# Fifth PSUM bank for the long-convolution units, small loads moved to the sync queue, and a reordered hand-over from the mixer to the shared experts

A Trainium2 kernel in raw Bass, reviewed for correctness before it was run.

## The reference

~~~python
import numpy as np
import jax
import jax.numpy as jnp
def _softmax(x, axis=-1):
    return jax.nn.softmax(x, axis=axis)
def _gelu(x):
    return jax.nn.gelu(x, approximate=True)
def _silu(x):
    return jax.nn.silu(x)
def _sigmoid(x):
    return jax.nn.sigmoid(x)
def _layernorm(x, axis=-1, eps=1e-05):
    m = jnp.mean(x, axis=axis, keepdims=True)
    v = jnp.var(x, axis=axis, keepdims=True)
    return (x - m) / jnp.sqrt(v + eps)
def _scatter_add(tgt, idx, src, axis=0):
    return tgt.at[idx].add(src)
def _segment_sum(src, seg, n):
    return jax.ops.segment_sum(src, seg, n)
kernel_name = 'mk_flamingo_gated_d1_seqx_r8_5dbd93'
def setup_inputs(seed: int=0):
    np.random.seed(seed)
    _w = jnp.asarray
    def _rec_inputs():
        import jax
        import jax.numpy as jnp
        _rk = jax.random.key(seed)
        x = 0.0003765 + 1 * jax.random.normal(jax.random.fold_in(_rk, 1), (8, 128, 256), jnp.float32)
        _lenS = 128 - jax.random.randint(jax.random.fold_in(_rk, 7), (8,), 0, max(1, 128 // 4) + 1, jnp.int32)
        _lenS2 = 128 - jax.random.randint(jax.random.fold_in(_rk, 8), (8,), 0, max(1, 128 // 4) + 1, jnp.int32)
        _ctx_2048P = jax.random.normal(jax.random.fold_in(_rk, 11), (8, 16, 256), jnp.float32)
        _ctx_2048c = jax.random.dirichlet(jax.random.fold_in(_rk, 511), 0.3 * jnp.ones((16,), jnp.float32), (8, 128))
        _ctx_2048t = jnp.einsum('bsk,bkd->bsd', _ctx_2048c, _ctx_2048P)
        _ctx_2048t = _ctx_2048t * jax.lax.rsqrt(jnp.mean(jnp.square(_ctx_2048t)) + 1e-12) * 0.953939
        ctx_2048 = -0.000292821 + 1.00034 * (_ctx_2048t + 0.3 * jax.random.normal(jax.random.fold_in(_rk, 611), (8, 128, 256), jnp.float32))
        _g = jax.random.normal(jax.random.fold_in(_rk, 9001), (2, 1), jnp.float32)
        _g = jnp.sign(_g) * jnp.maximum(jnp.abs(_g), 1.0) + (_g == 0) * 1.0
        g_xattn = _g[0]
        g_ffn = _g[1]
        return (x, ctx_2048, g_xattn, g_ffn)
    x, ctx_2048, g_xattn, g_ffn = _rec_inputs()
    def _L0_xattn_setup():
        import jax, jax.numpy as jnp
        import numpy as np
        key = jax.random.key(seed)
        k1, k2, k3, k4, k5 = jax.random.split(key, 5)
        B, D_MODEL, L = (2, 128, 256)
        HEAD_DIM = 8
        H = D_MODEL // HEAD_DIM
        return {'k': jax.random.normal(k1, (B, D_MODEL, L), dtype=jnp.float32), 'v': jax.random.normal(k2, (B, D_MODEL, L), dtype=jnp.float32), 'q': jax.random.normal(k3, (B, D_MODEL, L), dtype=jnp.float32), 'ssm_kernel': jax.random.normal(k4, (H, L), dtype=jnp.float32), 'D': jax.random.normal(k5, (H,), dtype=jnp.float32), 'head_dim': HEAD_DIM}
    _L0_xattn_all = _L0_xattn_setup()
    _L0_xattn_in = {k: v for k, v in _L0_xattn_all.items() if k in ('ssm_kernel', 'D')}
    del _L0_xattn_all
    def _L0_ffn_setup():
        import jax, jax.numpy as jnp
        import numpy as np
        B, S, H = (2, 256, 256)
        E, K, F = (32, 4, 176)
        FS = 704
        EPS = 1e-06
        CAP = 128
        key = jax.random.key(seed)
        ks = jax.random.split(key, 10)
        s = 0.02
        return {'hidden_states': jax.random.normal(ks[0], (B, S, H), jnp.float32), 'w_norm': 1.0 + 0.02 * jax.random.normal(ks[1], (H,), jnp.float32), 'w_router': s * jax.random.normal(ks[2], (H, E), jnp.float32), 'w_gate': s * jax.random.normal(ks[3], (E, H, F), jnp.float32), 'w_up': s * jax.random.normal(ks[4], (E, H, F), jnp.float32), 'w_down': s * jax.random.normal(ks[5], (E, F, H), jnp.float32), 'sw_gate': s * jax.random.normal(ks[6], (H, FS), jnp.float32), 'sw_up': s * jax.random.normal(ks[7], (H, FS), jnp.float32), 'sw_down': s * jax.random.normal(ks[8], (FS, H), jnp.float32), 'w_shared_gate': s * jax.random.normal(ks[9], (H, 1), jnp.float32)}
    _L0_ffn_all = _L0_ffn_setup()
    _L0_ffn_in = {k: v for k, v in _L0_ffn_all.items() if k in ('w_norm', 'w_router', 'w_gate', 'w_up', 'w_down', 'sw_gate', 'sw_up', 'sw_down', 'w_shared_gate')}
    del _L0_ffn_all
    return {'x': x, 'ctx_2048': ctx_2048, 'g_xattn': g_xattn, 'g_ffn': g_ffn, 'L0_xattn_ssm_kernel': _L0_xattn_in['ssm_kernel'], 'L0_xattn_D': _L0_xattn_in['D'], 'L0_ffn_w_norm': _L0_ffn_in['w_norm'], 'L0_ffn_w_router': _L0_ffn_in['w_router'], 'L0_ffn_w_gate': _L0_ffn_in['w_gate'], 'L0_ffn_w_up': _L0_ffn_in['w_up'], 'L0_ffn_w_down': _L0_ffn_in['w_down'], 'L0_ffn_sw_gate': _L0_ffn_in['sw_gate'], 'L0_ffn_sw_up': _L0_ffn_in['sw_up'], 'L0_ffn_sw_down': _L0_ffn_in['sw_down'], 'L0_ffn_w_shared_gate': _L0_ffn_in['w_shared_gate']}
def reference(x, ctx_2048, g_xattn, g_ffn, L0_xattn_ssm_kernel, L0_xattn_D, L0_ffn_w_norm, L0_ffn_w_router, L0_ffn_w_gate, L0_ffn_w_up, L0_ffn_w_down, L0_ffn_sw_gate, L0_ffn_sw_up, L0_ffn_sw_down, L0_ffn_w_shared_gate):
    import jax
    import jax.numpy as jnp
    def _L0_xattn_ref(k, v, q, ssm_kernel, D, head_dim):
        import jax, jax.numpy as jnp
        import numpy as np
        B, HD, L = k.shape
        H = HD // head_dim
        fft_size = 2 * L
        k_ = k.reshape(B, H, head_dim, L)
        v_ = v.reshape(B, H, head_dim, L)
        q_ = q.reshape(B, H, head_dim, L)
        kv = jnp.einsum('bhil,bhjl->bijhl', k_, v_)
        kv_f = jnp.fft.rfft(kv, n=fft_size)
        kernel_f = jnp.fft.rfft(ssm_kernel, n=fft_size)
        y = jnp.fft.irfft(kv_f * kernel_f, n=fft_size)[..., :L]
        out = y + kv * D[None, None, None, :, None]
        out = jnp.einsum('bijhl,bhil->bjhl', out, q_)
        out = jnp.transpose(out, (0, 2, 1, 3)).reshape(B, H * head_dim, L)
        return out.astype(k.dtype)
    def _L0_ffn_ref(hidden_states, w_norm, w_router, w_gate, w_up, w_down, sw_gate, sw_up, sw_down, w_shared_gate):
        import jax, jax.numpy as jnp
        import numpy as np
        B, S, H = (2, 256, 256)
        E, K, F = (32, 4, 176)
        FS = 704
        EPS = 1e-06
        CAP = 128
        inp = hidden_states
        xf = inp.astype(jnp.float32)
        var = jnp.mean(xf * xf, axis=-1, keepdims=True)
        x = (w_norm * (xf * jax.lax.rsqrt(var + EPS))).astype(inp.dtype)
        Bq, Sq, Hq = x.shape
        x = x.reshape(-1, Hq)
        T = Bq * Sq
        logits = x @ w_router
        probs = jax.nn.softmax(logits.astype(jnp.float32), axis=-1)
        w_topk, sel = jax.lax.top_k(probs, K)
        w_topk = w_topk.astype(x.dtype)
        flat_e = sel.reshape(-1)
        order = jnp.argsort(flat_e)
        sorted_e = flat_e[order]
        counts = jnp.zeros((E,), jnp.int32).at[flat_e].add(1)
        starts = jnp.cumsum(counts) - counts
        pos = jnp.arange(T * K) - starts[sorted_e]
        tok = order // K
        valid = pos < CAP
        dest = jnp.where(valid, pos, CAP)
        buf = jnp.zeros((E, CAP + 1, Hq), x.dtype).at[sorted_e, dest].set(x[tok])
        buf = buf[:, :CAP]
        g = jnp.einsum('ech,ehf->ecf', buf, w_gate)
        u = jnp.einsum('ech,ehf->ecf', buf, w_up)
        y = jnp.einsum('ecf,efh->ech', jax.nn.silu(g) * u, w_down)
        wv = w_topk.reshape(-1)[order] * valid.astype(x.dtype)
        gath = y[sorted_e, jnp.minimum(pos, CAP - 1)]
        out = jnp.zeros((T, Hq), x.dtype).at[tok].add(gath * wv[:, None])
        sh = jax.nn.silu(x @ sw_gate) * (x @ sw_up) @ sw_down
        sh = jax.nn.sigmoid(x @ w_shared_gate) * sh
        out = out + sh
        return inp + out.reshape(Bq, Sq, Hq)
    x = x + jnp.tanh(g_xattn[0]) * _L0_xattn_ref(ctx_2048, ctx_2048, _layernorm(x, axis=-1), L0_xattn_ssm_kernel, L0_xattn_D, 8)
    x = x + jnp.tanh(g_ffn[0]) * _L0_ffn_ref(_layernorm(x, axis=-1), L0_ffn_w_norm, L0_ffn_w_router, L0_ffn_w_gate, L0_ffn_w_up, L0_ffn_w_down, L0_ffn_sw_gate, L0_ffn_sw_up, L0_ffn_sw_down, L0_ffn_w_shared_gate)
    return x
_drawn_inputs = setup_inputs
def setup_inputs(seed=0):
    import zlib
    import numpy as np
    out = dict(_drawn_inputs(seed))
    spreads = {}
    factors = {'L0_ffn_w_norm': 8.0,
     'L0_ffn_w_router': 8.0,
     'L0_ffn_w_gate': 8.0,
     'L0_ffn_w_up': 8.0,
     'L0_ffn_w_down': 8.0,
     'L0_ffn_sw_gate': 8.0,
     'L0_ffn_sw_up': 8.0,
     'L0_ffn_sw_down': 8.0,
     'L0_ffn_w_shared_gate': 8.0}
    for name, (base, spread) in spreads.items():
        noise = np.random.default_rng([zlib.crc32(name.encode()), seed]).standard_normal(out[name].shape)
        drawn = base * np.exp(spread * noise) if base else spread * noise
        out[name] = jnp.asarray(drawn.astype(out[name].dtype))
    for name, factor in factors.items():
        out[name] = (out[name] * factor).astype(out[name].dtype)
    return out
~~~

## The kernel before

This version passed the check below.

Parts that the change does not touch are left out, as marked.

~~~python
import concourse.bass as bass
from concourse import mybir
from contextlib import ExitStack
F32, F32R, BF16, I32, U32 = mybir.dt.float32, mybir.dt.float32r, mybir.dt.bfloat16, mybir.dt.int32, mybir.dt.uint32
ALU, ACT, AX = mybir.AluOpType, mybir.ActivationFunctionType, mybir.AxisListType
def build(nc, x, ctx, g_xattn, g_ffn, ker, skip, w_norm, w_router, w_gate, w_up, w_down, sw_gate, sw_up,
          sw_down, w_sgate, out, filt_dram, slots_dram, yexp_dram):
    B, P, L = x.shape
    NHEAD = ker.shape[0]
    HD = P // NHEAD
    E, D, F = w_gate.shape
    FS = sw_gate.shape[1]
    TOPK, CAP = 4, 128
    EPS_LN, EPS_RMS = 1e-5, 1e-6
    GB = 2
    G = B // GB
    NB = L // P
    GC = NHEAD * GB * HD
    QH = 4
    UNITS = NB * NHEAD // QH
    HALF = F // 2
    NS = FS // F
    NR = E + 1
    RW, RX = 4, 2
    UN = 2 * RW
    FIRST = 6
    FILL = 2
    ZROWS = E * CAP // P
    SKIP_ROW = 8192.0
    with ExitStack() as es:
        sb = lambda name, shape, dt=F32: es.enter_context(nc.sbuf_tensor(name, shape, dt))
        sem = lambda name: es.enter_context(nc.semaphore(name))
        bank = [es.enter_context(nc.psum_tensor(f"bank{i}", [P, 512], F32)) for i in range(8)]
# ... lines 34 to 101 left out
        def sems(names):
            return [sem(n) for n in names.split()]
        in_filt, in_gates, in_small, in_shared, filt_out, slots_zeroed, rows_put, out_done = sems(
            "in_filt in_gates in_small in_shared filt_out slots_zeroed rows_put out_done")
        in_ctx = [sem(f"in_ctx{g}") for g in range(G)]
        in_x = [sem(f"in_x{g}") for g in range(G)]
        in_toep = [sem(f"in_toep{i}") for i in range(NHEAD // QH)]
        in_w = [sem(f"in_w{i}") for i in range(RW)]
        in_xe = [sem(f"in_xe{i}") for i in range(RX)]
# ... lines 111 to 113 left out
            "pool_step consts filt_ready tanh_ready gate_ready wr_ready split_hi split_lo")
        dve_step, ve_ready, sd_ready, rq_ready, rev_ready, q_ready, t_in, t_out = sems(
            "dve_step ve_ready sd_ready rq_ready rev_ready q_ready t_in t_out")
        kv_ready, kv0_ready, unit_done, unit_read, oT_ready, oT_out = sems("kv_ready kv0_ready unit_done unit_read oT_ready oT_out")
        rv_ask, rv_got, norm_ready, gain_ready, z_ready, base_ready, xnT_out, xnT_ready, logits_done, arg_ready, ex_ready = sems(
            "rv_ask rv_got norm_ready gain_ready z_ready base_ready xnT_out xnT_ready logits_done arg_ready ex_ready")
        chosen_ready, rank_done, route_ready = sems("chosen_ready rank_done route_ready")
        xt_done, xt_ready, gu_done, silu_done, a_ready, at_done, at_ready, dn_done, y_ready = sems(
            "xt_done xt_ready gu_done silu_done a_ready at_done at_ready dn_done y_ready")
        xs_hi_ready, xs_ready, sgu_done, ssilu_done, sa_ready, sat_done, sat_hi, sat_ready, sdn_done, sy_read = sems(
            "xs_hi_ready xs_ready sgu_done ssilu_done sa_ready sat_done sat_hi sat_ready sdn_done sy_read")
        added, tile_ready = sems("added tile_ready")
        B_OUT = bank[2]
        B_XT = bank[7]
        B_LOG = B_RANK = bank[3]
        unit_bank = [bank[0], bank[1], bank[4], bank[5]]
        NUB = len(unit_bank)
        prep_bank = lambda g, n: bank[2 + 4 * (g % 2) + n]
        def after(eng, semaphore, count, least):
            if not isinstance(count, int) or count >= least:
                eng.wait_ge(semaphore, count)
        block = es.enter_context(nc.Block())
        def w_load(eng, pair, slot):
            two = lambda w: w.rearrange("(n e) r f -> n e r f", e=2)[bass.ds(pair, 1)].rearrange(
                "n e (p c) f -> p (n e) (c f)", c=2)
            eng.dma_start(wgu[:, 2 * slot:2 * slot + 2, 0].rearrange("p e c f -> p e (c f)"), two(w_gate)).then_inc(in_w[slot], 16)
            eng.dma_start(wgu[:, 2 * slot:2 * slot + 2, 1].rearrange("p e c f -> p e (c f)"), two(w_up)).then_inc(in_w[slot], 16)
            eng.dma_start(wdn[:, 2 * slot:2 * slot + 2].rearrange("p e c f -> p e (c f)"), two(w_down)).then_inc(in_w[slot], 16)
        pair_rows = lambda t, pair: t.rearrange("(n e c) d -> n c e d", e=2, c=CAP)[bass.ds(pair, 1)].rearrange(
            "n c e d -> c (n e) d")
        @block.sync
        def _(sp):
            grp = lambda t, g: t[GB * g:GB * (g + 1)].rearrange("b p n -> p b n")
            sp.dma_start(filt_pad[:, P:], ker).then_inc(in_filt, 16)
            sp.dma_start(ctx_sb[:, 0:GB], grp(ctx, 0)).then_inc(in_ctx[0], 16)
            sp.dma_start(x_sb[:, 0:GB], grp(x, 0)).then_inc(in_x[0], 16)
            sp.wait_ge(filt_ready, 1)
            sp.dma_start(filt_dram, filt_pad[:]).then_inc(filt_out, 16)
            sp.dma_start(ctx_sb[:, GB:2 * GB], grp(ctx, 1)).then_inc(in_ctx[1], 16)
            sp.dma_start(x_sb[:, GB:2 * GB], grp(x, 1)).then_inc(in_x[1], 16)
            sp.wait_ge(filt_out, 16)
            for n in range(NHEAD // QH):
                sp.dma_start(toep[:, n * QH:(n + 1) * QH], bass.AP(
                    tensor=filt_dram.tensor, offset=1 + n * QH * (P + L), ap=[[1, P], [P + L, QH], [1, L]])).then_inc(in_toep[n], 16)
                if n < G - 2:
                    sp.dma_start(ctx_sb[:, GB * (n + 2):GB * (n + 3)], grp(ctx, n + 2)).then_inc(in_ctx[n + 2], 16)
                    sp.dma_start(x_sb[:, GB * (n + 2):GB * (n + 3)], grp(x, n + 2)).then_inc(in_x[n + 2], 16)
            sp.dma_start(sgu_raw[:, 0].rearrange("p c f -> p (c f)"), sw_gate.rearrange("(p c) f -> p (c f)", c=2)).then_inc(in_shared, 16)
            sp.dma_start(sgu_raw[:, 1].rearrange("p c f -> p (c f)"), sw_up.rearrange("(p c) f -> p (c f)", c=2)).then_inc(in_shared, 16)
            sp.dma_start(sdn_raw.rearrange("p s c d -> p s (c d)"), sw_down.rearrange("(s p c) d -> p s (c d)", s=NS, c=2)).then_inc(in_shared, 16)
            sp.wait_ge(pool_step, 3)
            sp.dma_start(slots_dram.rearrange("(p r) d -> p r d", r=ZROWS),
                         zeros[:].unsqueeze(1).broadcast_to((P, ZROWS, D))).then_inc(slots_zeroed, 16)
            sp.wait_ge(split_lo, 2)
            for pair in range(RW):
                w_load(sp, pair, pair)
            sp.wait_ge(rows_put, 16 * B * TOPK)
            def load_rows(pair, slot):
                sp.dma_start(xe[:, 2 * slot:2 * slot + 2], pair_rows(slots_dram, pair)).then_inc(in_xe[slot], 16)
            for pair in range(RX):
                load_rows(pair, pair)
            def pair_step(t, u, load_x=True, load_w=True, store=True):
                if load_x:
                    sp.wait_ge(xt_done, t * 2 + 2)
# ... lines 178 to 185 left out
            NP = E // 2
# ... lines 187 to 192 left out
            def store_tile(t):
                sp.dma_start(out[bass.ds(t, 1)].rearrange("o p n -> p (o n)"),
                             x_sb[:, bass.ds(t, 1)].rearrange("p o n -> p (o n)")).then_inc(out_done, 16)
            with sp.Fori(0, B - 1) as t:
                sp.wait_ge(tile_ready, t + 1)
# ... lines 198 to 201 left out
        def products(eng, g, hh, done):
            for m in range(NB):
                half = cT[:, g % 2, m, hh * GC // 2:(hh + 1) * GC // 2].rearrange("p (n i) -> p n i", i=HD)
                n = GC // 2 // HD
                eng.tensor_tensor(
                    kv[:, g % 2, m, hh * NHEAD // 2:(hh + 1) * NHEAD // 2].rearrange("p h (b j i) -> p (h b) j i", b=GB, j=HD),
                    half.unsqueeze(3).broadcast_to((P, n, HD, HD)),
                    half.unsqueeze(2).broadcast_to((P, n, HD, HD)), ALU.mult).then_inc(done, 1)
        @block.gpsimd
        def _(pool):
# ... lines 212 to 220 left out
            nc.gpsimd.iota(expert_no[:], [[1, E]], base=0, channel_multiplier=0,
                           allow_small_or_imprecise_dtypes=True).then_inc(consts, 1)
            def group_products(g, halves):
                pool.wait_ge(t_out, 4 * g + 2)
                if g >= 2:
                    pool.wait_ge(unit_done, UNITS * (g - 1))
                for hh in halves:
                    products(nc.gpsimd, g, hh, kv_ready)
            def scatter(p):
                pool.wait_ge(route_ready, p + 1)
                for b in range(GB * p, GB * (p + 1)):
                    for k in range(TOPK):
                        c = b * TOPK + k
                        nc.gpsimd.indirect_dma_start(
                            slots_dram, bass.IndirectOffsetOnAxis(ap=row_put[:, c:c + 1], axis=0), z[:, b, :], None,
                            bounds_check=E * CAP - 1, oob_is_err=False).then_inc(rows_put, 16)
            group_products(0, (1,))
# ... lines 238 to 246 left out
            pool.wait_ge(slots_zeroed, 16)
            for p in range(G):
                scatter(p)
            for n in range(RX):
                pool.wait_ge(y_out[n], 16 * (E // 2 // RX))
            for t in range(B):
                if t >= 2:
                    pool.wait_ge(in_back[t % 2], 16 * TOPK * (t // 2))
                for k in range(TOPK):
                    c = t * TOPK + k
                    nc.gpsimd.indirect_dma_start(back[:, t, k], None, yexp_dram, bass.IndirectOffsetOnAxis(
                        ap=row_get[:, c:c + 1], axis=0)).then_inc(in_back[t % 2], 16)
        @block.scalar
        def _(act):
            A = nc.scalar.activation
            bc = lambda ap, n: bass.AP(tensor=ap.tensor, offset=ap.offset, ap=[[0, P], [1, n]])
            act.dma_start(skip_sb[:], skip.rearrange("(h o) -> h o", o=1)).then_inc(in_filt, 16)
            def reverse(g):
                act.wait_ge(in_ctx[g], 16)
                if g >= 2:
                    act.wait_ge(t_in, 2 * (g - 2) + 1)
                A(ctx_rev[:, g % 2].rearrange("p b m t -> p (b m) t"),
                  ctx_sb[:, GB * g:GB * (g + 1)].rearrange("p b (m t) -> p (b m) t", m=NB)[:, :, ::-1], ACT.Copy).then_inc(rev_ready, 1)
            def root(n, gs):
                act.wait_ge(ve_ready, n)
                A(sd[:, gs], ve[:, gs], ACT.Sqrt).then_inc(sd_ready, 1)
            def normalise(g):
                act.wait_ge(rq_ready, 2 if g else 1)
                if g >= 2:
                    act.wait_ge(t_in, 2 * (g - 1))
                for j in range(GB):
                    b = GB * g + j
                    A(q_sb[:, g % 2, j], x_sb[:, b], ACT.Identity, bias=nbq[:, b:b + 1], scale=rq[:, b:b + 1]).then_inc(q_ready, 1)
            def transposed_out(g, n):
                act.wait_ge(t_in, 2 * g + n + 1)
                if g >= 2 and n == 0:
                    act.wait_ge(kv_ready, 4 * (g - 1) - 2)
                    act.wait_ge(kv0_ready, NB)
                dst = qT[:, g] if n else cT[:, g % 2]
                hb = QH * HD if n else HD
                for m in range(NB):
                    A(dst[:, m].rearrange("p (h b i) -> p b h i", b=GB, i=hb),
                      prep_bank(g, n)[:, m * GB * P:(m + 1) * GB * P].rearrange("p (b h i) -> p b h i", b=GB, i=hb),
                      ACT.Copy).then_inc(t_out, 1)
            act.wait_ge(dve_step, 1)
            A(primed[:], filt_pad[:, 0:1], ACT.Sqrt)
            reverse(0)
            transposed_out(0, 0)
            act.dma_start(gates[:, 0:1], bc(g_xattn, 1)).then_inc(in_gates, 16)
            act.dma_start(gates[:, 1:2], bc(g_ffn, 1)).then_inc(in_gates, 16)
            act.dma_start(wnc[:], w_norm.rearrange("(p c) -> p c", c=2)).then_inc(in_small, 16)
            act.dma_start(wr[:, :, 0:E], w_router.rearrange("(p c) e -> p c e", c=2)).then_inc(in_small, 16)
            act.dma_start(wsg[:], w_sgate.rearrange("(p c) e -> p (c e)", c=2)).then_inc(in_small, 16)
            root(1, slice(0, GB))
            normalise(0)
            reverse(1)
            transposed_out(0, 1)
            transposed_out(1, 0)
            act.wait_ge(in_gates, 32)
            A(tanh_g[:], gates[:], ACT.Tanh).then_inc(tanh_ready, 1)
            reverse(2)
            root(2, slice(GB, B))
            normalise(1)
            normalise(2)
            transposed_out(1, 1)
            transposed_out(2, 0)
            reverse(3)
            normalise(3)
# ... lines 315 to 319 left out
            A(sdn[0][:].rearrange("p s c d -> p (s c d)"), sdn_raw.rearrange("p s c d -> p (s c d)"), ACT.Copy).then_inc(split_hi, 1)
            act.wait_ge(in_small, 16 * 3)
            A(wr[:, :, E], wsg[:], ACT.Copy).then_inc(wr_ready, 1)
            def roots(p):
                act.wait_ge(rv_ask, 2 * (p + 1))
# ... lines 325 to 335 left out
            def rows_T_out(p):
                act.wait_ge(xnT_out, p + 1)
                for c in range(2):
                    A(xnT[:, GB * p:GB * (p + 1), c], B_XT[:].rearrange("p (b c t) -> p b c t", b=GB, c=2)[:, :, c], ACT.Copy,
                      scale=wnc[:, c:c + 1]).then_inc(xnT_ready, 1)
            def exps():
                act.wait_ge(arg_ready, G)
                A(ex[:], arg[:], ACT.Exp).then_inc(ex_ready, 1)
            def stage(t, u):
                after(act, sgu_done, NS * (t - 1), NS)
                A(xs[0][:, u].rearrange("p c t -> p (c t)"), xnT[:, bass.ds(t, 1)].rearrange("p o c t -> p (o c t)"),
                  ACT.Copy).then_inc(xs_hi_ready, 1)
            def sh_silu(v, u):
                act.wait_ge(sgu_done, v + 1)
                after(act, sa_ready, v - 1, 1)
                A(act_g[:, u], bank[u][:, 0:F], ACT.Silu).then_inc(ssilu_done, 1)
            def sh_aT(v, u):
                act.wait_ge(sat_done, v + 1)
                after(act, sdn_done, v - 1, 1)
                A(aS[0][:, u].rearrange("p c t -> p (c t)"), bank[4 + u][0:HALF, 0:2 * P], ACT.Copy).then_inc(sat_hi, 1)
            for p in range(G - 1):
                if p == G - 2:
                    stage(0, 0)
                    stage(1, 1)
                roots(p)
                rows(p)
                base(p)
                rows_T_out(p)
            roots(G - 1)
            rows(G - 1)
            rows_T_out(G - 1)
            base(G - 1)
            sh_silu(0, 0)
            for v in range(1, FILL * NS):
                sh_silu(v, v % 2)
                sh_aT(v - 1, 1 - v % 2)
            sh_aT(FILL * NS - 1, 1)
            exps()
            stage(FILL, FILL % 2)
            stage(FILL + 1, (FILL + 1) % 2)
            def ex_xT(e, u):
                act.wait_ge(xt_done, e + 1)
                after(act, gu_done, e - 1, 1)
                for c in range(2):
                    A(xeT[:, u, c], bank[2 + u][:, c * P:(c + 1) * P], ACT.Copy, scale=wnc[:, c:c + 1]).then_inc(xt_ready, 1)
            def ex_silu(e, u):
                act.wait_ge(gu_done, e + 1)
                if isinstance(e, int) and e < 2:
                    act.wait_ge(sa_ready, FILL * NS)
                else:
                    act.wait_ge(a_ready, e - 1)
                A(act_g[:, u], bank[u][:, 0:F], ACT.Silu).then_inc(silu_done, 1)
            def ex_y(e, pair, n):
                act.wait_ge(dn_done, e + 1)
                slot = n // 2
                after(act, y_out[slot], (pair - slot) * (16 // RX), 1)
                A(ye[:, n], bank[6 + n % 2][:, 0:D], ACT.Copy).then_inc(y_ready, 1)
            def ex_step(t, pair, c, xt=True, gu=True, y=True):
                if xt:
                    ex_xT(t + 1, (c + 1) % 2)
# ... lines 396 to 405 left out
            for t in range(E - UN + FIRST, E + 2):
                ex_step(t, t // 2, t % UN, xt=t + 1 < E, gu=t < E)
                if t == E:
                    act.wait_ge(a_ready, E)
                    sh_silu(FILL * NS, 0)
            for s in range(1, NS):
                v = FILL * NS + s
# ... lines 413 to 426 left out
        def _(dve):
            V = nc.vector
# ... lines 429 to 452 left out
                step(V.reciprocal(rq[:, gs], sd[:, gs]))
                settle()
                V.scalar_tensor_tensor(out=nbq[:, gs], in0=mv[:, gs, 0], scalar=-1.0, in1=rq[:, gs], op0=ALU.mult,
                                       op1=ALU.mult).then_inc(rq_ready, 1)
            def unit_mul(g, n):
                hq, lb = n // NB, n % NB
                v = UNITS * g + n
                dve.wait_ge(unit_done, v + 1)
                if n == 0:
                    dve.wait_ge(t_out, 4 * (g + 1))
                if v >= 3:
                    dve.wait_ge(oT_ready, v - 2)
                ncols = QH * GB
                q = qT[:, g, lb, hq * ncols * HD:(hq + 1) * ncols * HD].rearrange("p (n i) -> p n i", i=HD)
                V.tensor_tensor(prod[:, v % 3].rearrange("p (n j i) -> p n j i", j=HD, i=HD),
                                unit_bank[v % NUB][:].rearrange("p (n j i) -> p n j i", j=HD, i=HD),
                                q.unsqueeze(2).broadcast_to((P, ncols, HD, HD)), ALU.mult).then_inc(unit_read, 1)
            def unit_sum(g, n):
                hq, lb = n // NB, n % NB
                v = UNITS * g + n
                dve.wait_ge(unit_read, v + 1)
                V.tensor_reduce(oT[:, g % 2, lb].rearrange("p (b n) -> p b n", b=GB)[:, :, hq * QH * HD:(hq + 1) * QH * HD],
                                prod[:, v % 3].rearrange("p (b n i) -> p b n i", b=GB, i=HD), AX.X, ALU.add).then_inc(oT_ready, 1)
            def out_stats(p):
                dve.wait_ge(oT_out, p + 1)
                for j in range(GB):
                    step(V.bn_stats(stats2[:, j], B_OUT[:, j * L:(j + 1) * L]))
                settle()
                for j in range(GB):
                    step(V.bn_aggr(mv2[:, j], stats2[:, j]))
                settle()
                V.tensor_scalar(rv_in[:, 0], mv2[:, :, 1], EPS_LN, None, ALU.add).then_inc(rv_ask, 1)
                V.tensor_scalar(rv_in[:, 1], mv2[:, :, 1], 1.0 + EPS_RMS, EPS_LN * EPS_RMS, ALU.mult, ALU.add).then_inc(rv_ask, 1)
            def norms(p):
# ... lines 487 to 498 left out
                V.scalar_tensor_tensor(out=b_bias[:], in0=mv2[:, :, 0], scalar=-1.0, in1=b_gain[:], op0=ALU.mult,
                                       op1=ALU.mult).then_inc(gain_ready, 1)
            def choose(p):
                dve.wait_ge(logits_done, p + 1)
                ps = slice(GB * p, GB * (p + 1))
# ... lines 504 to 549 left out
            def stage_lo(t, u):
                dve.wait_ge(xs_hi_ready, t + 1)
                V.tensor_tensor(xs[1][:, u].rearrange("p c t -> p (c t)"), xnT[:, bass.ds(t, 1)].rearrange("p o c t -> p (o c t)"),
                                xs[0][:, u].rearrange("p c t -> p (c t)").bitcast(F32), ALU.subtract).then_inc(xs_ready, 1)
            def sh_mul(v, u):
                dve.wait_ge(ssilu_done, v + 1)
                after(dve, sat_done, v - 1, 1)
                V.tensor_tensor(act_u[:, u], act_g[:, u], bank[u][:, F:2 * F], ALU.mult).then_inc(sa_ready, 1)
            def sh_aT(v, u):
                dve.wait_ge(sat_hi, v + 1)
                V.tensor_tensor(aS[1][:, u].rearrange("p c t -> p (c t)"), bank[4 + u][0:HALF, 0:2 * P],
                                aS[0][:, u].rearrange("p c t -> p (c t)").bitcast(F32), ALU.subtract).then_inc(sat_ready, 1)
            def sh_y(t, u):
                dve.wait_ge(sdn_done, t * NS + NS)
                row = x_sb[:, bass.ds(t, 1)].rearrange("p o n -> p (o n)")
                V.scalar_tensor_tensor(out=row, in0=bank[6 + u][:, 0:D], scalar=w_sh[:, bass.ds(t, 1)], in1=row,
                                       op0=ALU.mult, op1=ALU.add).then_inc(sy_read, 1)
            q_stats(0)
# ... lines 568 to 573 left out
            for g in range(G):
                for n in range(UNITS):
                    unit_mul(g, n)
                    if g or n:
                        unit_sum(g, n - 1) if n else unit_sum(g - 1, UNITS - 1)
                    if g == 0 and n == 0:
                        q_stats(3)
                        q_ask(1, G - 1)
                    if g == 0 and n == 1:
                        q_scales(2, 1, G - 1)
                    if g == 0 and n == 6:
                        dve.wait_ge(tanh_ready, 1)
                        V.tensor_scalar(gate_ident[:], ident[:], tanh_g[:, 0:1], None, ALU.mult).then_inc(gate_ready, 1)
                    if g >= 2 and n == 1:
                        place(g - 2)
                    if g and n == 2:
                        out_stats(g - 1)
                    if g and n == 4:
                        norms(g - 1)
                    if g and n == 7:
                        choose(g - 1)
                    if g == G - 1 and n == 5:
                        stage_lo(0, 0)
                        stage_lo(1, 1)
            unit_sum(G - 1, UNITS - 1)
            place(G - 2)
            out_stats(G - 1)
            norms(G - 1)
            choose(G - 1)
            sh_mul(0, 0)
            place(G - 1)
            for v in range(1, FILL * NS):
                sh_mul(v, v % 2)
                sh_aT(v - 1, 1 - v % 2)
            sh_aT(FILL * NS - 1, 1)
            weights()
            dve.wait_ge(base_ready, GB * G)
            for t in range(FILL):
                sh_y(t, t % 2)
            stage_lo(FILL, FILL % 2)
            stage_lo(FILL + 1, (FILL + 1) % 2)
            def ex_mul(e, u):
                dve.wait_ge(silu_done, e + 1)
                after(dve, at_done, e - 1, 1)
                V.tensor_tensor(act_u[:, u], act_g[:, u], bank[u][:, F:2 * F], ALU.mult).then_inc(a_ready, 1)
            def ex_aT(e, u):
                dve.wait_ge(at_done, e + 1)
                after(dve, dn_done, e - 1, 1)
                V.tensor_copy(aT[:, u].rearrange("p c t -> p (c t)"), bank[4 + u][0:HALF, 0:2 * P]).then_inc(at_ready, 1)
            ex_mul(0, 0)
            for t in range(1, 4):
# ... lines 625 to 631 left out
            def add_row(t, u, k, count=None):
                if k == 0:
                    dve.wait_ge(in_back[u], (t - u) * (16 * TOPK // 2) + 16 * TOPK)
                    if not isinstance(t, int) or t < B - 1:
                        dve.wait_ge(sy_read, t + 1)
                else:
                    dve.wait_ge(added, t * (TOPK - 1) + k if count is None else count)
                row = x_sb[:, bass.ds(t, 1)].rearrange("p o n -> p (o n)")
                last = k == TOPK - 1 and not (isinstance(t, int) and t == B - 1)
                V.scalar_tensor_tensor(out=row, in0=back[:, bass.ds(t, 1), k].rearrange("p o n -> p (o n)"),
                                       scalar=w_tok[:, bass.ds(t, 1), k:k + 1].rearrange("p o k -> p (o k)"),
                                       in1=row, op0=ALU.mult, op1=ALU.add).then_inc(tile_ready if last else added, 1)
            def sh_tile(t, par, more):
                for s in range(NS):
# ... lines 646 to 651 left out
                    if more:
                        add_row(t - (FILL + 1), (par + FILL + 1) % 2, s)
                    else:
                        before_it = (t - FILL - 1) * (TOPK - 1) + 2 * s
                        add_row(t - (FILL + 1), (par + FILL + 1) % 2, s, before_it - 1)
# ... lines 657 to 662 left out
            with dve.Fori(0, (B - FILL - 2) // 2) as i:
                for u in range(2):
                    sh_tile(i * 2 + (FILL + 1 + u), (FILL + 1 + u) % 2, True)
            sh_tile(B - 1, (B - 1) % 2, False)
            sh_aT(B * NS - 1, 1)
# ... lines 668 to 671 left out
            sh_y(B - 1, (B - 1) % 2)
        @block.tensor
        def _(pe):
            T = nc.tensor
            pe.wait_ge(consts, 4)
            def prepare_T(g, n):
                pe.wait_ge(q_ready, GB * (g + 1)) if n else pe.wait_ge(rev_ready, g + 1)
                if g >= 2:
                    pe.wait_ge(t_out, 4 * (g - 2) + 2 * (n + 1))
                for m in range(NB):
                    for j in range(GB):
                        src = q_sb[:, g % 2, j, m * P:(m + 1) * P] if n else ctx_rev[:, g % 2, j, m]
                        last = T.transpose(prep_bank(g, n)[:, (m * GB + j) * P:(m * GB + j + 1) * P], src, ident[:])
                last.then_inc(t_in, 1)
            def unit(g, n):
                hq, lb = n // NB, n % NB
                v = UNITS * g + n
                second = hq * QH * 2 // NHEAD
                if g == 0:
                    pe.wait_ge(kv_ready, NB) if second else pe.wait_ge(kv0_ready, NB)
                    pe.wait_ge(in_toep[hq], 16)
                else:
                    pe.wait_ge(kv_ready, NB * (2 * g + second))
                if v >= NUB:
                    pe.wait_ge(unit_read, v - NUB + 1)
                for h in range(QH):
                    head = hq * QH + h
                    for m in range(lb + 1):
                        o = unit_bank[v % NUB][:].rearrange("p (b h n) -> p b h n", b=GB, h=QH)[:, :, h]
                        last = T.matmul(o, toep[:, head, (lb - m) * P:(lb - m + 1) * P],
                                        kv[:, g % 2, m, head].rearrange("p (b n) -> p b n", b=GB), start=(m == 0), stop=(m == lb))
                last.then_inc(unit_done, 1)
            def out_T(p):
                if p == 0:
                    pe.wait_ge(t_out, 4 * G)
                    pe.wait_ge(gate_ready, 1)
                else:
                    pe.wait_ge(base_ready, GB * p)
                T.matmul(B_OUT[:], ident[:], x_sb[:, GB * p:GB * (p + 1)].rearrange("p b l -> p (b l)"), start=True, stop=False)
                pe.wait_ge(oT_ready, UNITS * (p + 1))
                for j in range(GB):
                    for lb in range(NB):
                        last = T.matmul(B_OUT[:, (j * NB + lb) * P:(j * NB + lb + 1) * P],
                                        oT[:, p % 2, lb, j * P:(j + 1) * P], gate_ident[:], start=False,
                                        stop=(j == GB - 1 and lb == NB - 1))
                last.then_inc(oT_out, 1)
            def rows_T(p):
# ... lines 719 to 724 left out
            def logits(p):
# ... lines 726 to 729 left out
                for j in range(GB):
                    for c in range(2):
                        last = T.matmul(B_LOG[:, j * 64:j * 64 + NR], xnT[:, GB * p + j, c], wr[:, c], start=(c == 0), stop=(c == 1))
                last.then_inc(logits_done, 1)
            def ranks(p):
                pe.wait_ge(chosen_ready, p + 1)
                for j in range(GB):
                    b = GB * p + j
                    o = B_RANK[:, j * 64:j * 64 + E]
                    for s in range(b):
                        T.matmul(o, ones[:], chosen[:, s], start=(s == 0), stop=False)
                    last = T.matmul(o, before[:], chosen[:, b], start=(b == 0), stop=True)
                last.then_inc(rank_done, 1)
            PARTS = ((0, 0), (0, 1), (1, 0))
# ... lines 744 to 757 left out
            def sh_dn(t, v, u, par, s):
# ... lines 759 to 761 left out
                for c in range(2):
                    for n, (a, w) in enumerate(PARTS):
                        last = T.matmul(bank[6 + par][:, 0:D], aS[a][:, u, c], sdn[w][:, s, c], start=(s == 0 and c == 0 and n == 0),
                                        stop=(s == NS - 1 and c == 1 and n == 2))
                last.then_inc(sdn_done, 1)
            def sh_unit(t, par, s, first, between=()):
                v = t * NS + s
                if s == 0:
                    pe.wait_ge(xs_ready, t + 1)
                sh_gu(v, s % 2, par, s)
                for step in between:
                    step(G - 1)
                if s >= 1 or not first:
# ... lines 775 to 787 left out
            for g in range(G):
                for n in range(UNITS):
                    unit(g, n)
                    if g == 0 and n == 4:
                        prepare_T(1, 1)
                        prepare_T(2, 0)
                    if g == 0 and n == 6:
                        prepare_T(2, 1)
                        prepare_T(3, 0)
                    if g == 1 and n == 0:
                        prepare_T(3, 1)
                    if g >= 2 and n == 1:
                        rows_T(g - 2)
                    if g >= 2 and n == 2:
                        logits(g - 2)
                    if g >= 2 and n == 4:
                        ranks(g - 2)
                    if g and n == 3:
                        out_T(g - 1)
            rows_T(G - 2)
            logits(G - 2)
            ranks(G - 2)
            pe.wait_ge(split_lo, 2)
            pe.wait_ge(unit_read, UNITS * G - 3)
            sh_unit(0, 0, 0, True, between=(out_T,))
            pe.wait_ge(unit_read, UNITS * G)
            sh_unit(0, 0, 1, True, between=(rows_T, logits, ranks))
            for v in range(2, FILL * NS):
                sh_unit(v // NS, v // NS % 2, v % NS, v < NS)
            sh_end(FILL - 1, (FILL - 1) % 2)
            def ex_xt(e, pair, n):
                slot = n // 2
                if n % 2 == 0:
                    pe.wait_ge(in_xe[slot], (pair - slot) * (16 // RX) + 16)
                after(pe, xt_ready, e * 2 - 2, 1)
                for c in range(2):
                    last = T.transpose(bank[2 + n % 2][:, c * P:(c + 1) * P], xe[:, n].rearrange("p (d c) -> p c d", c=2)[:, c], ident[:])
                last.then_inc(xt_done, 1)
            def ex_gu(e, pair, n):
                u, slot = n % 2, n // 2
                pe.wait_ge(xt_ready, e * 2 + 2)
                if n % 2 == 0:
                    pe.wait_ge(in_w[slot], (pair - slot) * (48 // RW) + 48)
                if isinstance(e, int) and e < 2:
                    pe.wait_ge(sa_ready, FILL * NS)
                else:
                    pe.wait_ge(a_ready, e - 1)
                for c in range(2):
                    last = T.matmul(bank[u][:, 0:2 * F].rearrange("p (n f) -> p n f", n=2), xeT[:, u, c], wgu[:, n, :, c, :],
                                    start=(c == 0), stop=(c == 1))
                last.then_inc(gu_done, 1)
            def ex_at(e, n):
                u = n % 2
                pe.wait_ge(a_ready, e + 1)
                if isinstance(e, int) and e < 2:
                    pe.wait_ge(sat_ready, FILL * NS)
                else:
                    pe.wait_ge(at_ready, e - 1)
                for c in range(2):
                    last = T.transpose(bank[4 + u][0:HALF, c * P:(c + 1) * P],
                                       act_u[:, u].rearrange("p (f c) -> p c f", c=2)[:, c], ident[:])
                last.then_inc(at_done, 1)
            def ex_dn(e, n):
                u = n % 2
                pe.wait_ge(at_ready, e + 1)
                if isinstance(e, int) and e < 2:
                    pe.wait_ge(sy_read, FILL)
                else:
                    pe.wait_ge(y_ready, e - 1)
                for c in range(2):
                    last = T.matmul(bank[6 + u][:, 0:D], aT[:, u, c], wdn[:, n, c], start=(c == 0), stop=(c == 1))
                last.then_inc(dn_done, 1)
            def ex_step(t, pair, c):
# ... lines 861 to 890 left out
_INS = ["x", "ctx_2048", "g_xattn", "g_ffn", "L0_xattn_ssm_kernel", "L0_xattn_D", "L0_ffn_w_norm", "L0_ffn_w_router",
        "L0_ffn_w_gate", "L0_ffn_w_up", "L0_ffn_w_down", "L0_ffn_sw_gate", "L0_ffn_sw_up", "L0_ffn_sw_down",
        "L0_ffn_w_shared_gate"]
def kernel(**inputs):
# ... lines 895 to 901 left out
    for name in _INS:
        a = np.ascontiguousarray(inputs[name])
        arrays[f"in_{name}"] = a
        args.append(nc.dram_tensor(f"in_{name}", a.shape, f32, kind="ExternalInput").ap())
# ... lines 906 to 908 left out
    out = nc.dram_tensor("out", x.shape, f32, kind="ExternalOutput").ap()
    filt = nc.dram_tensor("filt_scratch", (heads, 128 + taps), f32).ap()
    slots = nc.dram_tensor("slots_scratch", (experts * 128, width), f32).ap()
    yexp = nc.dram_tensor("yexp_scratch", (experts * 128, width), f32).ap()
# ... lines 913 to 916 left out
~~~

## The change

The second half of the convolution units rotates over five PSUM banks instead of four, so that TensorE can run further ahead of VectorE once the transposes no longer need bank 6. The gate, norm and router loads move from the ScalarE queue to the sync queue, which frees ScalarE in the prologue. At the end of the mixer, the last `out_T` and `out_stats` run before the ranking work of the group before, and the first shared-expert silu runs before the last `base`, to shorten the critical chain into the feed-forward part.

~~~diff
--- before.py
+++ after.py
@@ -125,10 +125,12 @@
         added, tile_ready = sems("added tile_ready")
         B_OUT = bank[2]
         B_XT = bank[7]
         B_LOG = B_RANK = bank[3]
-        unit_bank = [bank[0], bank[1], bank[4], bank[5]]
-        NUB = len(unit_bank)
+        UB = [bank[0], bank[1], bank[4], bank[5], bank[6]]
+        MORE = UNITS * G // 2
+        unit_bank = lambda v: UB[v % 4] if v < MORE else UB[(v - MORE) % 5]
+        last_user = lambda v: v - 4 if v < MORE + 4 else v - 5
         prep_bank = lambda g, n: bank[2 + 4 * (g % 2) + n]
         def after(eng, semaphore, count, least):
             if not isinstance(count, int) or count >= least:
                 eng.wait_ge(semaphore, count)
@@ -150,15 +152,21 @@
             sp.wait_ge(filt_ready, 1)
             sp.dma_start(filt_dram, filt_pad[:]).then_inc(filt_out, 16)
             sp.dma_start(ctx_sb[:, GB:2 * GB], grp(ctx, 1)).then_inc(in_ctx[1], 16)
             sp.dma_start(x_sb[:, GB:2 * GB], grp(x, 1)).then_inc(in_x[1], 16)
+            bc = lambda ap, n: bass.AP(tensor=ap.tensor, offset=ap.offset, ap=[[0, P], [1, n]])
+            sp.dma_start(gates[:, 0:1], bc(g_xattn, 1)).then_inc(in_gates, 16)
+            sp.dma_start(gates[:, 1:2], bc(g_ffn, 1)).then_inc(in_gates, 16)
             sp.wait_ge(filt_out, 16)
             for n in range(NHEAD // QH):
                 sp.dma_start(toep[:, n * QH:(n + 1) * QH], bass.AP(
                     tensor=filt_dram.tensor, offset=1 + n * QH * (P + L), ap=[[1, P], [P + L, QH], [1, L]])).then_inc(in_toep[n], 16)
                 if n < G - 2:
                     sp.dma_start(ctx_sb[:, GB * (n + 2):GB * (n + 3)], grp(ctx, n + 2)).then_inc(in_ctx[n + 2], 16)
                     sp.dma_start(x_sb[:, GB * (n + 2):GB * (n + 3)], grp(x, n + 2)).then_inc(in_x[n + 2], 16)
+            sp.dma_start(wnc[:], w_norm.rearrange("(p c) -> p c", c=2)).then_inc(in_small, 16)
+            sp.dma_start(wr[:, :, 0:E], w_router.rearrange("(p c) e -> p c e", c=2)).then_inc(in_small, 16)
+            sp.dma_start(wsg[:], w_sgate.rearrange("(p c) e -> p (c e)", c=2)).then_inc(in_small, 16)
             sp.dma_start(sgu_raw[:, 0].rearrange("p c f -> p (c f)"), sw_gate.rearrange("(p c) f -> p (c f)", c=2)).then_inc(in_shared, 16)
             sp.dma_start(sgu_raw[:, 1].rearrange("p c f -> p (c f)"), sw_up.rearrange("(p c) f -> p (c f)", c=2)).then_inc(in_shared, 16)
             sp.dma_start(sdn_raw.rearrange("p s c d -> p s (c d)"), sw_down.rearrange("(s p c) d -> p s (c d)", s=NS, c=2)).then_inc(in_shared, 16)
             sp.wait_ge(pool_step, 3)
@@ -258,9 +266,8 @@
                         ap=row_get[:, c:c + 1], axis=0)).then_inc(in_back[t % 2], 16)
         @block.scalar
         def _(act):
             A = nc.scalar.activation
-            bc = lambda ap, n: bass.AP(tensor=ap.tensor, offset=ap.offset, ap=[[0, P], [1, n]])
             act.dma_start(skip_sb[:], skip.rearrange("(h o) -> h o", o=1)).then_inc(in_filt, 16)
             def reverse(g):
                 act.wait_ge(in_ctx[g], 16)
                 if g >= 2:
@@ -291,13 +298,8 @@
             act.wait_ge(dve_step, 1)
             A(primed[:], filt_pad[:, 0:1], ACT.Sqrt)
             reverse(0)
             transposed_out(0, 0)
-            act.dma_start(gates[:, 0:1], bc(g_xattn, 1)).then_inc(in_gates, 16)
-            act.dma_start(gates[:, 1:2], bc(g_ffn, 1)).then_inc(in_gates, 16)
-            act.dma_start(wnc[:], w_norm.rearrange("(p c) -> p c", c=2)).then_inc(in_small, 16)
-            act.dma_start(wr[:, :, 0:E], w_router.rearrange("(p c) e -> p c e", c=2)).then_inc(in_small, 16)
-            act.dma_start(wsg[:], w_sgate.rearrange("(p c) e -> p (c e)", c=2)).then_inc(in_small, 16)
             root(1, slice(0, GB))
             normalise(0)
             reverse(1)
             transposed_out(0, 1)
@@ -363,10 +365,10 @@
                 rows_T_out(p)
             roots(G - 1)
             rows(G - 1)
             rows_T_out(G - 1)
+            sh_silu(0, 0)
             base(G - 1)
-            sh_silu(0, 0)
             for v in range(1, FILL * NS):
                 sh_silu(v, v % 2)
                 sh_aT(v - 1, 1 - v % 2)
             sh_aT(FILL * NS - 1, 1)
@@ -464,9 +466,9 @@
                     dve.wait_ge(oT_ready, v - 2)
                 ncols = QH * GB
                 q = qT[:, g, lb, hq * ncols * HD:(hq + 1) * ncols * HD].rearrange("p (n i) -> p n i", i=HD)
                 V.tensor_tensor(prod[:, v % 3].rearrange("p (n j i) -> p n j i", j=HD, i=HD),
-                                unit_bank[v % NUB][:].rearrange("p (n j i) -> p n j i", j=HD, i=HD),
+                                unit_bank(v)[:].rearrange("p (n j i) -> p n j i", j=HD, i=HD),
                                 q.unsqueeze(2).broadcast_to((P, ncols, HD, HD)), ALU.mult).then_inc(unit_read, 1)
             def unit_sum(g, n):
                 hq, lb = n // NB, n % NB
                 v = UNITS * g + n
@@ -589,16 +591,17 @@
                     if g and n == 2:
                         out_stats(g - 1)
                     if g and n == 4:
                         norms(g - 1)
-                    if g and n == 7:
+                    if g and n == 7 and g < G - 1:
                         choose(g - 1)
                     if g == G - 1 and n == 5:
                         stage_lo(0, 0)
                         stage_lo(1, 1)
             unit_sum(G - 1, UNITS - 1)
+            choose(G - 2)
+            out_stats(G - 1)
             place(G - 2)
-            out_stats(G - 1)
             norms(G - 1)
             choose(G - 1)
             sh_mul(0, 0)
             place(G - 1)
@@ -691,14 +694,14 @@
                     pe.wait_ge(kv_ready, NB) if second else pe.wait_ge(kv0_ready, NB)
                     pe.wait_ge(in_toep[hq], 16)
                 else:
                     pe.wait_ge(kv_ready, NB * (2 * g + second))
-                if v >= NUB:
-                    pe.wait_ge(unit_read, v - NUB + 1)
+                if last_user(v) >= 0 and v != MORE + 4:
+                    pe.wait_ge(unit_read, last_user(v) + 1)
                 for h in range(QH):
                     head = hq * QH + h
                     for m in range(lb + 1):
-                        o = unit_bank[v % NUB][:].rearrange("p (b h n) -> p b h n", b=GB, h=QH)[:, :, h]
+                        o = unit_bank(v)[:].rearrange("p (b h n) -> p b h n", b=GB, h=QH)[:, :, h]
                         last = T.matmul(o, toep[:, head, (lb - m) * P:(lb - m + 1) * P],
                                         kv[:, g % 2, m, head].rearrange("p (b n) -> p b n", b=GB), start=(m == 0), stop=(m == lb))
                 last.then_inc(unit_done, 1)
             def out_T(p):
@@ -805,13 +808,13 @@
                     if g and n == 3:
                         out_T(g - 1)
             rows_T(G - 2)
             logits(G - 2)
+            out_T(G - 1)
             ranks(G - 2)
             pe.wait_ge(split_lo, 2)
-            pe.wait_ge(unit_read, UNITS * G - 3)
-            sh_unit(0, 0, 0, True, between=(out_T,))
             pe.wait_ge(unit_read, UNITS * G)
+            sh_unit(0, 0, 0, True)
             sh_unit(0, 0, 1, True, between=(rows_T, logits, ranks))
             for v in range(2, FILL * NS):
                 sh_unit(v // NS, v // NS % 2, v % NS, v < NS)
             sh_end(FILL - 1, (FILL - 1) % 2)
~~~

## The check

The check is the build for the chip, then a run in the instruction-level simulator with its race detector on. The run must end, and the outputs must be finite and agree with the reference within bounds. The ways it can end:

A. it passes
B. a data race: two accesses to the same memory (SBUF, PSUM or DRAM) that nothing orders, a PSUM bank conflict among them
C. a semaphore race: a wait that different increments can meet, or an increment or clear that is not ordered with a wait and can change what the wait sees
D. deadlock or hang: instructions wait on each other for ever, whether the build finds the cycle, the simulator stops, or the run times out
E. NaN or inf turns up in an output or on the way
F. wrong values: finite, but they differ from the reference by more than the check allows
G. a read of memory that was never written or still holds another tile's data, or an access out of bounds
H. the build refuses the kernel: no space, an operand or instruction that the hardware rules do not allow, or a check of the builder such as low-precision accumulation
I. the chip stops the program with an error

## The review, before the run

Sizes: G=4, UNITS=8, so there are 32 units and MORE=16. NS=4 and FILL=2.

**Unit bank rotation.** Units 0..15 use `UB[v % 4]`, and units 16..31 use `UB[(v - 16) % 5]`.
- Units 16..19 land in banks 0, 1, 4, 5, whose last users are 12..15. `last_user` gives v-4 for them, which matches.
- Units 21..31 reuse the bank of v-5: 21 after 16, 25 after 20, 31 after 26. This matches too.
- `unit_mul` takes its bank from the same function, so writer and reader agree.

**Unit 20, first use of bank 6.** This place deserves the least trust, because `v != MORE + 4` drops the wait.
- Bank 6 is also `prep_bank(1, 0)` and `prep_bank(3, 0)`. TensorE writes those and ScalarE reads them in `transposed_out`.
- The Trainium skill's PSUM page says two engines on one bank and quadrant collide, so an order is required.
- `out_T(0)` runs after unit 11 and holds `pe.wait_ge(t_out, 4 * G)`. Eight `transposed_out` calls with two increments each make exactly 16, so every transpose has been read before unit 12.
- The transposes are on the same TensorE queue. Each head starts with `start=(m == 0)`, so stale written-bits do no harm.

**Into the shared experts.** Unit 31 is in bank 0, which `sh_gu(0)` overwrites. The old wait for 29 reads would now be too small, but the code waits `unit_read, UNITS * G` first. That also frees bank 1, banks 4/5 for the transposes and bank 6 (unit 30) for `sh_dn`.

**Moved `out_T(3)`.** It writes bank 2 after `base_ready >= 6`. `base(2)` follows `rows(2)` on ScalarE, and that follows `out_stats(2)` and `norms(2)` on VectorE. It also waits `oT_ready >= 32`, which `unit_sum(3, 7)` supplies.

**Deadlock at the tail.**
- TensorE: `rows_T(2)`, `logits(2)`, `out_T(3)`, `ranks(2)`, `sh_gu(0)`, `sh_gu(1)`, `rows_T(3)`, `logits(3)`, `ranks(3)`.
- VectorE: `unit_sum(31)`, `choose(2)`, `out_stats(3)`, `place(2)`, `norms(3)`, `choose(3)`, `sh_mul(0)`, `place(3)`.
- `choose(2)` needs only `logits(2)`. `out_stats(3)` needs `out_T(3)`, which does not need `choose(2)`. `place(2)` needs `ranks(2)`, which needs `choose(2)`. No cycle.
- Earlier stalls still resolve. `choose(1)` waits for `logits(1)` after unit 26, which needs 22 reads, and 24 are done. `place(1)` waits for `ranks(1)` after unit 28, which needs 24, and 26 are done.

**Bank 3.** `logits(3)` overwrites ranks read by `place(2)`. It depends on `rows(3)`, hence on `norms(3)`, which stays after `place(2)` on VectorE.

**VectorE scratch.** `out_stats(3)` overwrites `rv_in` only after `oT_out >= 4`, which implies `base(2)` and therefore `roots(2)`. `choose(3)` waits for logits that depend on the `norm_ready` increment in `norms(3)`, so the VectorE writes before that increment, those of `choose(2)` and `place(2)` among them, are ordered.

**`base(3)` after `sh_silu(0, 0)`.** `sh_silu(0, 0)` needs only `sgu_done >= 1`, so ScalarE cannot block itself. `sh_y` waits `base_ready, GB * G` explicitly. Bank 2 is next written by `ex_xt(0)`, after `sh_silu(1)` has passed through `ssilu_done` and `sa_ready` to TensorE. `sh_silu(1)` follows `base(3)`, so the read is ordered.

**Loads on the sync queue.** `in_gates` still totals 32 and `in_small` 48, matching their waits. The gate loads follow `filt_ready`. ScalarE already depended on that through `reverse(1)` and `in_ctx[1]`, so no new cycle appears. The small loads follow no wait that depends on the tanh. `bc` moved together with its only visible callers.

**Shapes and numerics.** All banks are `[P, 512]` F32. No arithmetic changes.

**Residual doubt.** The omitted lines of `norms`, `choose`, `place`, `rows_T` and `logits` could hold an order that the move disturbs, or a leftover use of `NUB` or `bc`. The visible dependencies make the first unlikely.

A 0.90, B 0.04, C 0.01, D 0.02, E 0.005, F 0.01, G 0.005, H 0.005, I 0.005

Forecast: A

## The result

The version passed the check.

## Which parts matter

Each of these was run through the same check:

- the change without its part at lines 161 to 262 (from `sp.dma_start(sgu_raw[:, 0].rearrange("p c f -> p (c f)"), sw_gate.rear`) of the kernel before: deadlocked ("DeadlockException: Deadlock detected! / simulate(): machine quiescent with 57 timeline(s) still parked — deadlock: /   core 0 I-1117: parked on SemWait { wait: SyncWait { sync_type: semaphore, id: 153, ant_name: Some("rv_got"), wait_mode: sem_ge_imm, wait_value: Some(1), wait_reg: None }, receive_overhead_ns: 7 }")

## Why

The version passed, and one run with a part left out bears on it. The rest is read from the code.

**Moved loads: settled by a run.**
- The part left out holds the three new loads of `wnc`, `wr` and `wsg` on the sync queue and the removal of `bc` from the ScalarE block.
- The old loads on ScalarE are removed by another part, which stayed in. In that run nothing printed increments `in_small`.
- ScalarE reaches `act.wait_ge(in_small, 16 * 3)` before its first call of `roots`, so it would stop there.
- The message shows a wait on `rv_got` for 1. The lines that produce and wait for `rv_got` are not printed. By name and place, the waiter is VectorE in `norms(0)` and the holder is `roots(0)` on ScalarE, behind the `in_small` wait.
- With the part in, three loads give 48, the exact count waited for. The sync queue reaches them without any wait on a result that needs them: only `filt_ready` and `filt_out` stand before them.

**Bank 6 as fifth unit bank.**
- Units 16..31 use `UB[(v - MORE) % 5]`, so unit 20 is the first in bank 6, and `v != MORE + 4` skips its wait.
- Earlier tenants are the transposes of `prep_bank(g, 0)` for odd `g`, read by ScalarE.
- TensorE passes `pe.wait_ge(t_out, 4 * G)` in `out_T(0)`, after unit 11. The count 16 is all of the `t_out` increments (4 groups, 2 calls, 2 each), so bank 6 has been read out.
- Had the fifth bank come into use before unit 12, that order would be missing. Not run.

**The switch from four banks to five.**
- Units 16..19 fall in the banks of 12..15, and `last_user` gives `v - 4`. From 21 on it gives `v - 5`.
- Using `v - 5` for 16..19 would wait for one read too few and could let a matmul overwrite a bank under VectorE. Not run.

**Bank 0 into the shared experts.**
- Unit 31 lies in bank 0. `out_T(G - 1)` now comes first on TensorE and waits for `oT_ready` 32. The last increment comes from `unit_sum(3, 7)`, which itself waits for 32 reads.
- The later `pe.wait_ge(unit_read, UNITS * G)` states the same order again.

**The tail.**
- VectorE runs `choose(2)`, `out_stats(3)`, `place(2)`, `norms(3)`. TensorE runs `logits(2)`, `out_T(3)`, `ranks(2)`.
- `ranks(2)` waits for `chosen_ready` 3. The one printed wait of `choose(2)` is for `logits_done` 3, which `logits(2)` gives. By its printed waits, `out_T(3)` needs neither `choose(2)` nor `ranks(2)`.
- With `choose(2)` behind `place(2)`, VectorE would wait for ranks that wait for `choose(2)`. That takes `place` to wait for the ranks; its body is not printed. Not run.
- `place(2)` also stays ahead of `norms(3)`. In the printed lines that is what keeps `logits(3)`, reached through `rows(3)`, from overwriting bank 3 while `place(2)` still reads it; the waits at the head of `logits` are not printed and may order it as well. Not run.

**`base(3)` after `sh_silu(0, 0)`.**
- ScalarE has already passed `rows_T_out(3)`, which needs `rows_T(3)`. On TensorE that runs after the first `sh_gu`, so the `sgu_done` wait cannot block ScalarE.
- VectorE still waits `base_ready, GB * G` before `sh_y`.

**Not settled.** No run removes the bank, tail or silu parts. The bodies of `norms`, `choose`, `place`, `rows`, `base`, `rows_T` and `logits` are not printed, or only in part.

## On a chip

The pass leaves open whether the intended overlap gains time on a chip, since no timing is shown. The Trainium skill's PSUM page says a collision of two engines on one bank and quadrant ends the run with an error and can give wrong data; the waits in the code order the banks that were traced, and no chip run is shown.

## The review in hindsight

The forecast was right. The deciding step was closing the skipped wait of unit 20 with `pe.wait_ge(t_out, 4 * G)` in `out_T(0)`, together with the unit-by-unit count of `last_user`. The line that `in_small` still totals 48 was also the right thing to count: the run without the sync-queue loads of `wnc`, `wr` and `wsg` deadlocked.

One step is loose. "The old wait for 29 reads would now be too small" overlooks that `out_T(G - 1)` was moved ahead of it on TensorE and waits for `oT_ready` 32. `unit_sum` waits on `unit_read`, so all 32 reads are already ordered there. `ranks(G - 2)`, also ahead of the first `sh_gu`, gives the same order: it waits for `chosen_ready` 3, and `choose(2)` now follows `unit_sum(3, 7)` on VectorE. The remark holds for the count of 29 taken alone.

The doubt about a leftover `NUB` or `bc` is closed by the pass.

## What to carry to other kernels

When loads move from one queue to another, count the semaphore's increments over all queues after the move: removing the old loads without adding the new ones deadlocked here, and the wait in the message was on another semaphore than the one that lost its loads. When a PSUM rotation changes length partway, work out each unit's previous tenant by number across the switch, and include other users of a newly added bank, because the Trainium skill's PSUM page makes a collision an error and not a stall.
